# A change to a kernel

A Trainium2 kernel in Tile. Each change is traced through the code before it is run; then its result is given, and at the end why.

## The inputs

From the reference program:

~~~python
kernel_name = 'mk_gps_d2_gnn_r8_e1eda8'
~~~

The reference program's inputs, by name, type and shape:

~~~text
x: float32 [1250, 512]
src: int32 [20000]
dst: int32 [20000]
L0_gnn_W_self: float32 [512, 512]
L0_gnn_W_neigh: float32 [512, 512]
L0_gnn_bias: float32 [512]
L0_gnn_gamma: float32 [512]
L0_gnn_beta: float32 [512]
L0_mix_w: float32 [256, 512]
L0_mix_Wkqv: float32 [512, 1536]
L0_mix_bkqv: float32 [1536]
L0_mix_Wo: float32 [512, 512]
L0_mix_bo: float32 [512]
L0_mix_W1: float32 [512, 512]
L0_mix_b1: float32 [512]
L0_mix_W2: float32 [512, 512]
L0_mix_b2: float32 [512]
L0_mix_g1: float32 [512]
L0_mix_be1: float32 [512]
L0_mix_g2: float32 [512]
L0_mix_be2: float32 [512]
L0_ffn_r_w1: float32 [512, 128]
L0_ffn_r_b1: float32 [128]
L0_ffn_r_w2: float32 [128, 3]
L0_ffn_r_b2: float32 [3]
L0_ffn_wq0: float32 [512, 512]
L0_ffn_wk0: float32 [512, 512]
L0_ffn_wv0: float32 [512, 512]
L0_ffn_wo0: float32 [512, 512]
L0_ffn_wq1: float32 [512, 512]
L0_ffn_wk1: float32 [512, 256]
L0_ffn_wv1: float32 [512, 256]
L0_ffn_wo1: float32 [512, 512]
L0_ffn_wq2: float32 [512, 512]
L0_ffn_wk2: float32 [512, 64]
L0_ffn_wv2: float32 [512, 64]
L0_ffn_wo2: float32 [512, 512]
L1_gnn_eps: float32 []
L1_gnn_W1: float32 [512, 1024]
L1_gnn_b1: float32 [1024]
L1_gnn_g1: float32 [1024]
L1_gnn_be1: float32 [1024]
L1_gnn_W2: float32 [1024, 512]
L1_gnn_b2: float32 [512]
L1_gnn_g2: float32 [512]
L1_gnn_be2: float32 [512]
L1_mix_W_in: float32 [512, 512]
L1_mix_b_in: float32 [512]
L1_mix_Wq: float32 [64, 32]
L1_mix_Wk: float32 [64, 32]
L1_mix_Wv: float32 [64, 64]
L1_mix_W_out: float32 [512, 512]
L1_mix_b_out: float32 [512]
L1_ffn_W_router: float32 [512, 32]
L1_ffn_b_router: float32 [32]
L1_ffn_W_up: float32 [8, 512, 1365]
L1_ffn_b_up: float32 [8, 1365]
L1_ffn_W_down: float32 [32, 1365, 512]
L1_ffn_b_down: float32 [32, 512]
~~~

## The kernel

This version passes the check below. Parts that the changes do not touch are left out, as marked.

~~~python
from contextlib import ExitStack
import concourse.bass as bass
import concourse.tile as tile
from concourse import mybir
from concourse.masks import make_identity
from concourse._compat import with_exitstack
F32 = mybir.dt.float32
BF16 = mybir.dt.bfloat16
I16 = mybir.dt.int16
I32 = mybir.dt.int32
U32 = mybir.dt.uint32
AF = mybir.ActivationFunctionType
ALU = mybir.AluOpType
AX = mybir.AxisListType
PSUM = bass.MemoryType.PSUM
DRAM = bass.MemoryType.DRAM
N = 1250
E = 20000
D = 512
P = 128
TP = 125
NT = N // TP
EC = E // TP
ND = D // P
HEADS = 8
DH = 64
FM = 256
NE = 32
NG = 8
CAP = N // NE
FF = 1365
NF = 11
FT = FF - (NF - 1) * P
SL = 32
CH = EC // NT
SLACK = 3
HN = N // 2
PACK = 4096
CHUNKS = [range(max(0, CH * t - SLACK), min(EC, CH * (t + 1) + SLACK)) for t in range(NT)]
TILES = [[t for t in range(NT) if c in CHUNKS[t]] for c in range(EC)]
assert max(len(c) for c in CHUNKS) * TP < PACK
BLOCKS = [(0, 4), (4, 4), (8, 2)]
VEC = {}
# ... lines 44 to 49 left out
NVEC = sum(w for _, w in VEC.values())
ROWS = {n: i for i, n in enumerate(("gnn_bias", "gnn_gamma", "gnn_beta", "mix_bv", "mix_bo", "mix_b2"))}
@with_exitstack
def kernel_body(ctx: ExitStack, tc: tile.TileContext, t, out):
    nc = tc.nc
    cons = ctx.enter_context(tc.tile_pool(name="cons", bufs=1))
    small = ctx.enter_context(tc.tile_pool(name="small", bufs=4))
    resp = ctx.enter_context(tc.tile_pool(name="resp", bufs=1))
    dramp = ctx.enter_context(tc.tile_pool(name="dramp", bufs=1, space=DRAM))
    w8 = tc.alloc_tile_pool(name="w8", bufs=4)
    xr = resp.tile([TP, NT, D], F32, name="xr")
    for i in range(NT):
        nc.gpsimd.dma_start(xr[:, i, :], t["x"][i * TP:(i + 1) * TP, :])
    early = tc.alloc_tile_pool(name="early", bufs=1)
    ident = cons.tile([P, P], F32, name="ident")
    make_identity(nc, ident)
    ones = cons.tile([P, P], F32, name="ones")
    nc.vector.memset(ones, 1.0)
    neghalf = early.tile([P, FM], F32, name="neghalf")
    nc.vector.memset(neghalf, -0.5)
    eps5 = cons.tile([P, 1], F32, name="eps5")
    nc.vector.memset(eps5, 1e-5)
    iota = early.tile([P, N + 3], I16, name="iota")
    nc.gpsimd.iota(iota, pattern=[[1, N + 3]], base=0, channel_multiplier=0, allow_small_or_imprecise_dtypes=True)
    vec = cons.tile([P, NVEC], F32, name="vec")
    nc.sync.dma_start(vec, t["vec"])
    misc = cons.tile([P, 36], F32, name="misc")
    nc.sync.dma_start(misc, t["misc"].to_broadcast([P, 36]))
    edges = early.tile([TP, 2, EC], F32, name="edges")
    smod = early.tile([TP, EC], F32, name="smod")
    sval = early.tile([TP, EC], F32, name="sval")
    near = early.tile([1, 1], I32, name="near")
    wr = cons.tile([P, ND, NE], F32, name="wr")
    nc.sync.dma_start(wr, t["W_router"].rearrange("(k p) n -> p k n", p=P))
    def v_(name, c, p=P):
        a = VEC[name][0] + c
        return vec[:p, a:a + 1]
    def load_w(ap, name):
        w = w8.tile([P, ND, D], F32, name=name, tag="w8")
        nc.sync.dma_start(w, ap.rearrange("(k p) n -> p k n", p=P))
        return w
    def row(pool, name, tag="row"):
        r = pool.tile([TP, D], F32, name=name, tag=tag)
        nc.sync.dma_start(r, t["rows"][ROWS[name]:ROWS[name] + 1, :].to_broadcast([TP, D]))
        return r
    def stats(src, tiles):
        mv = small.tile([TP, NT, 2], F32, name="mv")
        rs = small.tile([TP, NT], F32, name="rs")
        a, b = tiles[0], tiles[-1] + 1
        for i in tiles:
            st = small.tile([TP, 6], F32, name="st")
            nc.vector.bn_stats(st, src(i))
            nc.vector.bn_aggr(mv[:, i, :], st)
        nc.scalar.activation(rs[:, a:b], mv[:, a:b, 1], AF.Sqrt, bias=eps5[:TP])
        nc.vector.reciprocal(rs[:, a:b], rs[:, a:b])
        return mv, rs
    def norm(dst, src, mv, rs, i):
        nc.vector.tensor_scalar(dst, src, mv[:, i, 0:1], rs[:, i:i + 1], ALU.subtract, ALU.mult)
    def to_T(psum, src, tiles, put):
        for c in range(ND):
            ps = psum.tile([P, 512], F32, name="ps_t", tag="mm")
            for j, i in enumerate(tiles):
                nc.tensor.transpose(ps[:, j * TP:(j + 1) * TP], src(i)[:, c * P:(c + 1) * P], ident[:TP, :TP])
            put(c, ps[:, :len(tiles) * TP])
    def mm_T(psum, w, xT, nk, m, width, put):
        ps = psum.tile([P, 512], F32, name="ps_f", tag="mm")
        for k in range(nk):
            nc.tensor.matmul(ps[:, :width], w(k)[:, m * P:(m + 1) * P], xT(k), start=k == 0, stop=k == nk - 1)
        put(ps[:, :width])
    def mm_N(psum, terms, put, width=D):
        ps = psum.tile([TP, 512], F32, name="ps_n", tag="mm")
        for k, (a, b) in enumerate(terms):
            nc.tensor.matmul(ps[:, :width], a, b, start=k == 0, stop=k == len(terms) - 1)
        put(ps[:, :width])
    def tiles_of(b):
        return list(range(b[0], b[0] + b[1]))
    def span(b):
        return slice(b[0] * TP, (b[0] + b[1]) * TP)
    with ExitStack() as l0:
        bigp = l0.enter_context(tc.tile_pool(name="l0big", bufs=1))
        xn = bigp.tile([TP, NT, D], F32, name="xn")
        mv, rs = stats(lambda i: xr[:, i, :], range(NT))
        for i in range(NT):
            norm(xn[:, i, :], xr[:, i, :], mv, rs, i)
        with tc.tile_pool(name="ed", bufs=1) as ed, tc.tile_pool(name="edps", bufs=1, space=PSUM) as edps:
            eidx = ed.tile([EC // 2, 2, 2, TP], I32, name="eidx")
            for j, n in enumerate(("src", "dst")):
                nc.gpsimd.dma_start(eidx[:, j, :, :], t[n].rearrange("(h c e) -> c h e", h=2, e=TP))
            eflt = ed.tile([EC // 2, 4, TP], F32, name="eflt")
            nc.vector.tensor_copy(eflt, eidx.rearrange("c j h e -> c (j h) e"))
            ps = edps.tile([P, 4, EC // 2], F32, name="ps_e")
# ... lines 141 to 146 left out
            step = ed.tile([TP, 11, CH], F32, name="step")
            nc.gpsimd.iota(step, pattern=[[TP, 11], [0, CH]], base=0, channel_multiplier=0, allow_small_or_imprecise_dtypes=True)
            step = step.rearrange("p a b -> p (a b)")
            over = ed.tile([TP, EC], F32, name="over")
# ... lines 151 to 153 left out
            under = ed.tile([TP, EC], F32, name="under")
# ... lines 155 to 158 left out
            bad = small.tile([TP, 1], F32, name="bad")
            nc.vector.tensor_reduce(bad, over, AX.X, ALU.add)
            ps = edps.tile([P, 512], F32, name="ps_b")
            nc.tensor.matmul(ps[:1, 0:1], bad, ones[:TP, 0:1], start=True, stop=True)
            nc.vector.tensor_scalar(near, ps[:1, 0:1], 0.0, None, ALU.is_equal)
        with ExitStack() as mx:
            big = mx.enter_context(tc.tile_pool(name="mxbig", bufs=1))
            blk = mx.enter_context(tc.tile_pool(name="mxblk", bufs=2))
            psum = mx.enter_context(tc.tile_pool(name="mxps", bufs=8, space=PSUM))
            wk = load_w(t["mix_Wkqv"][:, 0:D], "wk")
            wT = big.tile([P, ND, FM], F32, name="wT")
# ... lines 170 to 176 left out
            x2T = big.tile([P, ND, N], F32, name="x2T")
            mv2, rs2 = stats(lambda i: xn[:, i, :], range(NT))
            for b in BLOCKS:
                x2 = blk.tile([TP, 4, D], F32, name="x2")
                for i in tiles_of(b):
                    norm(x2[:, i - b[0], :], xn[:, i, :], mv2, rs2, i)
                def put(c, ps):
                    nc.vector.tensor_scalar(x2T[:, c, span(b)], ps, v_("mix_g1", c), v_("mix_be1", c), ALU.mult, ALU.add)
                to_T(psum, lambda i: x2[:, i - b[0], :], tiles_of(b), put)
            kp = big.tile([TP, NT, FM], F32, name="kp")
            qpT = big.tile([P, 2, N], F32, name="qpT")
            vn = big.tile([TP, NT, D], F32, name="vn")
            def project(w, bias, b):
                a = blk.tile([P, ND, 500], F32, name="kq")
                a2 = blk.tile([P, ND, 500], F32, name="kq2")
                width = b[1] * TP
                for m in range(ND):
                    def put(ps):
                        nc.vector.tensor_scalar(a[:, m, :width], ps, v_(bias, m), None, ALU.add)
                        nc.scalar.activation(a2[:, m, :width], ps, AF.Square, bias=v_(bias, m))
                    mm_T(psum, lambda k: w[:, k, :], lambda k: x2T[:, k, span(b)], ND, m, width, put)
                return a, a2
# ... lines 199 to 215 left out
            for b in BLOCKS:
                qT, q2T = project(wq, "mix_bq", b)
                width = b[1] * TP
                for m in range(2):
                    ps = psum.tile([P, 512], F32, name="ps_q", tag="mm")
# ... lines 221 to 226 left out
            ksum = big.tile([P, 2, P], F32, name="ksum")
            kv = big.tile([P, 2, D], F32, name="kv")
            for m in range(2):
                ps = psum.tile([P, 512], F32, name="ps_ks", tag="mm")
# ... lines 231 to 233 left out
                ps = psum.tile([P, 512], F32, name="ps_kv", tag="mm")
# ... lines 235 to 239 left out
            for b in BLOCKS:
                width = b[1] * TP
                ps = psum.tile([P, 512], F32, name="ps_d", tag="mm")
                for m in range(2):
                    nc.tensor.matmul(ps[:, :width], ksum[:, m, :], qpT[:, m, span(b)], start=m == 0, stop=m == 1)
                rd = blk.tile([P, 500], F32, name="rd")
                nc.vector.tensor_scalar(rd[:, :width], ps[:, :width], 1e-8, None, ALU.add)
                nc.vector.reciprocal(rd[:, :width], rd[:, :width])
                yT = blk.tile([P, ND, 500], F32, name="yT", tag="kq")
# ... lines 249 to 260 left out
            for b in BLOCKS:
                width = b[1] * TP
                h = blk.tile([TP, 4, D], F32, name="h", tag="x2")
                hT = blk.tile([P, ND, 500], F32, name="hT", tag="kq2")
                for i in tiles_of(b):
                    norm(h[:, i - b[0], :], vn[:, i, :], mv3, rs3, i)
                def put(c, ps):
                    nc.vector.tensor_scalar(hT[:, c, :width], ps, v_("mix_g2", c), v_("mix_be2", c), ALU.mult, ALU.add)
                to_T(psum, lambda i: h[:, i - b[0], :], tiles_of(b), put)
                gT = blk.tile([P, ND, 500], F32, name="gT", tag="kq")
# ... lines 271 to 275 left out
                for i in tiles_of(b):
                    s = slice((i - b[0]) * TP, (i - b[0] + 1) * TP)
                    nc.gpsimd.tensor_tensor(vn[:, i, :], vn[:, i, :], b2, ALU.add)
                    def put(ps):
                        nc.vector.tensor_add(vn[:, i, :], ps, vn[:, i, :])
                        nc.gpsimd.tensor_tensor(xr[:, i, :], xr[:, i, :], vn[:, i, :], ALU.add)
                    mm_N(psum, [(gT[:, k, s], w2[:, k, :]) for k in range(ND)], put)
        atp = tc.alloc_tile_pool(name="atp", bufs=1, side="right")
        AT = atp.tile([TP, NT, N], F32, name="AT")
# ... lines 285 to 287 left out
        with tc.If(flag == 1) as cmp:
            with tc.tile_pool(name="ohs", bufs=32) as oh, tc.tile_pool(name="dec", bufs=2) as dec, \
                    tc.tile_pool(name="ohps", bufs=2, space=PSUM) as ohps, tc.tile_pool(name="otps", bufs=4, space=PSUM) as otps:
                rows_of = {}
                def one_hot(c):
                    os = oh.tile([TP, HN], BF16, name="os")
                    nc.vector.tensor_scalar(os, iota[:TP, :HN], smod[:, c:c + 1], sval[:, c:c + 1], ALU.is_equal, ALU.mult)
                    a, n = TILES[c][0] * TP, len(TILES[c])
                    od = oh.tile([TP, 2 * TP + 3], BF16, name="od")
                    nc.vector.tensor_scalar(
                        od[:, :n * TP + 3], iota[:TP, a:a + n * TP + 3], edges[:, 1, c:c + 1], None, ALU.is_equal
                    )
                    return os, od
                for d in range(NT):
                    ps = ohps.tile([P, 2, 512], F32, name="ps_a")
# ... lines 303 to 311 left out
                    A = dec.tile([TP, N], F32, name="A")
                    for n, (x, y) in enumerate(((0, 313), (313, HN))):
                        v, lo, hi = ps[:TP, n, :y - x], A[:, x:y], A[:, HN + x:HN + y]
                        nc.vector.tensor_scalar(hi, v, -0.34 * PACK, 1.0 / PACK, ALU.add, ALU.mult)
                        nc.vector.tensor_scalar(hi, hi, 12582912.0, 12582912.0, ALU.add, ALU.subtract)
                        nc.vector.scalar_tensor_tensor(lo, hi, -float(PACK), v, op0=ALU.mult, op1=ALU.add)
                    for b in BLOCKS:
                        pt = otps.tile([TP, 4, TP], F32, name="ps_at")
                        for i in tiles_of(b):
                            nc.tensor.transpose(pt[:, i - b[0], :], A[:, i * TP:(i + 1) * TP], ident[:TP, :TP])
                        nc.scalar.copy(AT[:, b[0]:b[0] + b[1], d * TP:(d + 1) * TP], pt[:, :b[1], :])
        with cmp.Else():
            with tc.tile_pool(name="oh", bufs=6) as oh, tc.tile_pool(name="ohpg", bufs=2, space=PSUM) as ohps:
                for q in range(NT // 2):
                    pss = [ohps.tile([TP, 3, 512], F32, name=f"ps_a{j}", bufs=1) for j in range(2)]
                    for c in range(EC):
                        os = oh.tile([TP, 2 * TP], BF16, name="osg")
                        od = oh.tile([TP, N], BF16, name="odg")
                        nc.vector.tensor_scalar(
                            os, iota[:TP, q * 2 * TP:(q + 1) * 2 * TP], edges[:, 0, c:c + 1], None, ALU.is_equal
                        )
                        nc.vector.tensor_scalar(od, iota[:TP, :N], edges[:, 1, c:c + 1], None, ALU.is_equal)
                        for j in range(2):
                            for n, b in enumerate(BLOCKS):
                                nc.tensor.matmul(
                                    pss[j][:, n, :b[1] * TP], os[:, j * TP:(j + 1) * TP], od[:, span(b)],
                                    start=c == 0, stop=c == EC - 1,
                                )
                    for j in range(2):
                        for n, b in enumerate(BLOCKS):
                            nc.scalar.copy(AT[:, 2 * q + j, span(b)], pss[j][:, n, :b[1] * TP])
        with ExitStack() as gn:
            big = gn.enter_context(tc.tile_pool(name="gnbig", bufs=1))
            blk = gn.enter_context(tc.tile_pool(name="gnblk", bufs=2))
            psum = gn.enter_context(tc.tile_pool(name="gnps", bufs=8, space=PSUM))
# ... lines 347 to 349 left out
            xnT = big.tile([P, ND, N], F32, name="xnT")
            for b in BLOCKS:
                to_T(psum, lambda i: xn[:, i, :], tiles_of(b), lambda c, ps: nc.any.tensor_copy(xnT[:, c, span(b)], ps))
            for b in BLOCKS:
                width = b[1] * TP
                ps = psum.tile([P, 512], F32, name="ps_g", tag="mm")
                for i in range(NT):
                    nc.tensor.matmul(ps[:, :width], ones[:TP, :], AT[:, i, span(b)], start=i == 0, stop=i == NT - 1)
                rdeg = blk.tile([P, 500], F32, name="rdeg")
                nc.vector.tensor_scalar(rdeg[:, :width], ps[:, :width], 1.0, None, ALU.max)
                nc.vector.reciprocal(rdeg[:, :width], rdeg[:, :width])
                nmT = blk.tile([P, ND, 500], F32, name="nmT")
                for m in range(ND):
                    mm_T(
                        psum, lambda k: xn[:, k, :], lambda k: AT[:, k, span(b)], NT, m, width,
                        lambda ps: nc.vector.tensor_mul(nmT[:, m, :width], ps, rdeg[:, :width]),
                    )
                h = blk.tile([TP, 4, D], F32, name="hg")
                for i in tiles_of(b):
                    s = slice((i - b[0]) * TP, (i - b[0] + 1) * TP)
                    mm_N(
                        psum,
# ... lines 372 to 382 left out
    early.release()
    with ExitStack() as at:
        qkv = at.enter_context(tc.tile_pool(name="qkv", bufs=1))
        qT = qkv.tile([P, ND, N], F32, name="qT")
        kT = qkv.tile([P, ND, N], F32, name="kT")
        vn = qkv.tile([TP, NT, D], F32, name="va")
        with ExitStack() as rt:
            big = rt.enter_context(tc.tile_pool(name="rtbig", bufs=1))
            tmp = rt.enter_context(tc.tile_pool(name="rttmp", bufs=2))
            psum = rt.enter_context(tc.tile_pool(name="rtps", bufs=8, space=PSUM))
            rw1 = big.tile([P, ND, P], F32, name="rw1")
            nc.sync.dma_start(rw1, t["r_w1"].rearrange("(k p) n -> p k n", p=P))
            rw2 = big.tile([P, 3], F32, name="rw2")
            nc.sync.dma_start(rw2, t["r_w2"])
            rowid = big.tile([P, ND], F32, name="rowid")
            nc.gpsimd.iota(rowid, pattern=[[P, ND]], base=0, channel_multiplier=1, allow_small_or_imprecise_dtypes=True)
            xaT = big.tile([P, ND, N], F32, name="xaT")
            mv, rs = stats(lambda i: xr[:, i, :], range(NT))
            for b in BLOCKS:
                xa = {i: tmp.tile([TP, D], F32, name="xa", bufs=6) for i in tiles_of(b)}
                for i in tiles_of(b):
                    norm(xa[i], xr[:, i, :], mv, rs, i)
                to_T(
                    psum, lambda i: xa[i], tiles_of(b),
                    lambda c, ps: nc.any.tensor_copy(xaT[:, c, span(b)], ps),
                )
            mean = big.tile([P, ND], F32, name="mean")
            nc.vector.tensor_reduce(mean, xaT, AX.X, ALU.add)
            nc.vector.tensor_scalar(mean, mean, 1.0 / N, None, ALU.mult)
            ps = psum.tile([P, 512], F32, name="ps_r", tag="mm")
            for k in range(ND):
                nc.tensor.matmul(ps[:, 0:1], rw1[:, k, :], mean[:, k:k + 1], start=k == 0, stop=k == ND - 1)
            hid = big.tile([P, 1], F32, name="hid")
            nc.scalar.activation(hid, ps[:, 0:1], AF.Relu, bias=v_("r_b1", 0))
            hidb = big.tile([P, P], F32, name="hidb")
            nc.vector.tensor_scalar(hidb, ones, hid, None, ALU.mult)
            ps = psum.tile([P, 512], F32, name="ps_l", tag="mm")
            nc.tensor.matmul(ps[:, 0:3], hidb, rw2, start=True, stop=True)
            lg = big.tile([P, 3], F32, name="lg")
            nc.vector.tensor_add(lg, ps[:, 0:3], misc[:, 0:3])
            top = big.tile([P, 1], F32, name="top")
            nc.vector.tensor_reduce(top, lg, AX.X, ALU.max)
            is_ = big.tile([P, 2], F32, name="is_")
            nc.vector.tensor_scalar(is_, lg[:, 0:2], top, None, ALU.is_equal)
            sel = big.tile([P, 2], F32, name="sel")
            nc.vector.tensor_scalar(sel[:, 0:1], is_[:, 0:1], -1.0, 1.0, ALU.mult, ALU.add)
            nc.vector.tensor_scalar(sel[:, 1:2], is_[:, 1:2], -1.0, 2.0, ALU.mult, ALU.add)
            pick = big.tile([P, 1], F32, name="pick")
            nc.vector.tensor_scalar(pick, sel[:, 0:1], sel[:, 1:2], float(D), ALU.mult, ALU.mult)
            rows = big.tile([P, ND], I32, name="rows")
            nc.vector.tensor_scalar(rows, rowid, pick, None, ALU.add)
            wa = {}
            for n in ("wq", "wk", "wv", "wo"):
                wa[n] = w8.tile([P, ND, D], F32, name="a_" + n, tag="w8")
                for k in range(ND):
                    nc.gpsimd.indirect_dma_start(
                        out=wa[n][:, k, :], out_offset=None, in_=t[n],
                        in_offset=bass.IndirectOffsetOnAxis(ap=rows[:, k:k + 1], axis=0),
                    )
            for n, dst in (("wk", kT), ("wq", qT)):
                for b in BLOCKS:
                    for m in range(ND):
                        mm_T(
                            psum, lambda k: wa[n][:, k, :], lambda k: xaT[:, k, span(b)], ND, m, b[1] * TP,
                            lambda ps: nc.any.tensor_copy(dst[:, m, span(b)], ps),
                        )
            for i in range(NT):
                mm_N(
                    psum, [(xaT[:, k, i * TP:(i + 1) * TP], wa["wv"][:, k, :]) for k in range(ND)],
                    lambda ps: nc.any.tensor_copy(vn[:, i, :], ps),
                )
        with ExitStack() as sm:
            pp = sm.enter_context(tc.tile_pool(name="pp", bufs=3))
            ptp = sm.enter_context(tc.tile_pool(name="ptp", bufs=2))
            psc = sm.enter_context(tc.tile_pool(name="psc", bufs=2, space=PSUM))
            ppt = sm.enter_context(tc.tile_pool(name="ppt", bufs=2, space=PSUM))
            SCALE = DH ** -0.5
            for h in range(HEADS):
                c, p0 = h // 2, (h % 2) * DH
                hp = slice(p0, p0 + DH)
                for g in range(NT // 2):
                    probs = []
                    for i in (2 * g, 2 * g + 1):
                        sc = psc.tile([TP, 3, 512], F32, name="sc")
                        for n, b in enumerate(BLOCKS):
                            nc.tensor.matmul(
                                sc[:, n, :b[1] * TP], qT[hp, c, i * TP:(i + 1) * TP], kT[hp, c, span(b)],
                                start=True, stop=True,
                            )
                        nm = small.tile([TP, 2], F32, name="nm")
                        nc.vector.tensor_reduce(nm[:, 0:1], sc[:, 0:2, :500], AX.XY, ALU.max, negate=True)
                        nc.vector.tensor_reduce(nm[:, 1:2], sc[:, 2, :250], AX.X, ALU.max, negate=True)
                        nb = small.tile([TP, 1], F32, name="nb")
                        nc.vector.tensor_scalar(nb, nm[:, 0:1], nm[:, 1:2], SCALE, ALU.min, ALU.mult)
                        pr = pp.tile([TP, N], F32, name="pr")
                        sums = small.tile([TP, 2], F32, name="sums")
                        nc.scalar.activation(
                            pr[:, 0:1000].rearrange("p (a b) -> p a b", a=2), sc[:, 0:2, :500], AF.Exp,
                            bias=nb, scale=SCALE, accum_out=sums[:, 0:1],
                        )
                        nc.scalar.activation(pr[:, 1000:N], sc[:, 2, :250], AF.Exp, bias=nb, scale=SCALE, accum_out=sums[:, 1:2])
                        ri = small.tile([TP, 1], F32, name="ri")
                        nc.vector.tensor_add(ri, sums[:, 0:1], sums[:, 1:2])
                        nc.vector.reciprocal(ri, ri)
                        nc.vector.tensor_scalar(pr, pr, ri, None, ALU.mult)
                        probs.append(pr)
                    pT = ptp.tile([TP, NT, 2 * TP], F32, name="pT")
                    for k in range(0, NT, 2):
                        ps = ppt.tile([P, 2, 2 * TP], F32, name="ps_p", tag="pt")
                        for kk in range(2):
                            for j in range(2):
                                nc.tensor.transpose(
                                    ps[:TP, kk, j * TP:(j + 1) * TP], probs[j][:, (k + kk) * TP:(k + kk + 1) * TP], ident[:TP, :TP]
                                )
                        nc.any.tensor_copy(pT[:, k:k + 2, :], ps[:TP])
                    ps = ppt.tile([P, 2, 2 * TP], F32, name="ps_o", tag="pt")
                    for k in range(NT):
                        nc.tensor.matmul(
                            ps[hp, 0, :], vn[:, k, h * DH:(h + 1) * DH], pT[:, k, :], start=k == 0, stop=k == NT - 1
                        )
                    nc.any.tensor_copy(qT[hp, c, g * 2 * TP:(g + 1) * 2 * TP], ps[hp, 0, :])
        with tc.tile_pool(name="aops", bufs=4, space=PSUM) as psum:
            for i in range(NT):
                mm_N(
                    psum, [(qT[:, k, i * TP:(i + 1) * TP], wa["wo"][:, k, :]) for k in range(ND)],
                    lambda ps: nc.vector.tensor_add(xr[:, i, :], ps, xr[:, i, :]),
                )
    LOADS = [w for g in range(NG) for w in [("up", g)] + [("down", 4 * g + j) for j in range(4)]]
    FIRST, SECOND = 2, 4
    pools, expw = [], {}
    def load(n):
        while len(expw) < min(n, len(LOADS)):
            k = len(expw)
            pool = pools[0 if k % (FIRST + SECOND) < FIRST else 1]
            kind, j = LOADS[k]
            w = pool.tile([P, NF * D], F32, name="expw", tag="expw")
            if kind == "up":
                w = w[:, :ND * FF].rearrange("p (k f) -> p k f", k=ND)
                nc.sync.dma_start(w, t["W_up"][j].rearrange("(k p) f -> p k f", p=P))
            else:
                w = w.rearrange("p (k h) -> p k h", k=NF)
                nc.sync.dma_start(w, t["W_down"][j].rearrange("(k p) h -> p k h", p=P))
            expw[kind, j] = w
    with ExitStack() as l1:
        bigp = l1.enter_context(tc.tile_pool(name="l1big", bufs=1))
        psum = l1.enter_context(tc.tile_pool(name="l1ps", bufs=8, space=PSUM))
        xT = bigp.tile([P, ND, N], F32, name="xT")
        hT = bigp.tile([P, ND, N], F32, name="hT1")
        with tc.tile_pool(name="xn3p", bufs=1) as xp:
            xn = xp.tile([TP, NT, D], F32, name="xn3")
            mv, rs = stats(lambda i: xr[:, i, :], range(NT))
            w1 = [load_w(t["l1_W1"][:, j * D:(j + 1) * D], f"l1w1{j}") for j in range(2)]
            w2 = [load_w(t["l1_W2"][j * D:(j + 1) * D, :], f"l1w2{j}") for j in range(2)]
            for b in BLOCKS:
                for i in tiles_of(b):
                    norm(xn[:, i, :], xr[:, i, :], mv, rs, i)
                to_T(psum, lambda i: xn[:, i, :], tiles_of(b), lambda c, ps: nc.any.tensor_copy(xT[:, c, span(b)], ps))
            eps1 = small.tile([P, 1], F32, name="eps1")
            nc.vector.tensor_scalar(eps1, misc[:, 35:36], 1.0, None, ALU.add)
            for b in BLOCKS:
                for m in range(ND):
                    mm_T(
                        psum, lambda k: xn[:, k, :], lambda k: AT[:, k, span(b)], NT, m, b[1] * TP,
                        lambda ps: nc.vector.scalar_tensor_tensor(
                            hT[:, m, span(b)], xT[:, m, span(b)], eps1, ps, op0=ALU.mult, op1=ALU.add
                        ),
                    )
        atp.release()
        pools.append(ctx.enter_context(tc.tile_pool(name="expa", bufs=FIRST, side="right", reuse_waits="tile")))
        load(FIRST)
        def batch_norm_relu(dst, z, g, be):
            st = small.tile([P, 3, 6], F32, name="bst")
            for n, b in enumerate(BLOCKS):
                nc.vector.bn_stats(st[:, n, :], z[:, span(b)])
            mv = small.tile([P, 2], F32, name="bmv")
            nc.vector.bn_aggr(mv, st)
            sc = small.tile([P, 2], F32, name="bsc")
            nc.scalar.activation(sc[:, 0:1], mv[:, 1:2], AF.Sqrt, bias=eps5)
            nc.vector.reciprocal(sc[:, 0:1], sc[:, 0:1])
            nc.vector.tensor_mul(sc[:, 0:1], sc[:, 0:1], g)
            nc.vector.tensor_scalar(dst, z, mv[:, 0:1], sc[:, 0:1], ALU.subtract, ALU.mult)
            nc.scalar.activation(dst, dst, AF.Relu, bias=be)
        zp = l1.enter_context(tc.tile_pool(name="zp", bufs=1))
        zT = zp.tile([P, 2 * ND, N], F32, name="zT")
        for m in range(2 * ND):
            for b in BLOCKS:
                mm_T(
                    psum, lambda k: w1[m // ND][:, k, :], lambda k: hT[:, k, span(b)], ND, m % ND, b[1] * TP,
                    lambda ps: nc.scalar.activation(zT[:, m, span(b)], ps, AF.Identity, bias=v_("b1", m)),
                )
            batch_norm_relu(zT[:, m, :], zT[:, m, :], v_("g1", m), v_("be1", m))
        gT = hT
        for m in range(ND):
            for b in BLOCKS:
                mm_T(
                    psum, lambda k: w2[k // ND][:, k % ND, :], lambda k: zT[:, k, span(b)], 2 * ND, m, b[1] * TP,
                    lambda ps: nc.scalar.activation(gT[:, m, span(b)], ps, AF.Identity, bias=v_("b2", m)),
                )
            batch_norm_relu(gT[:, m, :], gT[:, m, :], v_("g2", m), v_("be2", m))
            nc.gpsimd.tensor_tensor(gT[:, m, :], gT[:, m, :], xT[:, m, :], ALU.add)
        with ExitStack() as sa:
            big = sa.enter_context(tc.tile_pool(name="sabig", bufs=1))
            blk = sa.enter_context(tc.tile_pool(name="sablk", bufs=2))
            win = load_w(t["l1_W_in"], "win")
            wout = load_w(t["l1_W_out"], "wout")
            bq = big.tile([P, 2 * SL], F32, name="bq")
            bk = big.tile([P, 2 * SL], F32, name="bk")
            bvv = big.tile([P, P], F32, name="bvv")
            for w, n, width in ((bq, "l1_Wq", SL), (bk, "l1_Wk", SL), (bvv, "l1_Wv", DH)):
                nc.vector.memset(w, 0.0)
                for j in range(2):
                    nc.sync.dma_start(w[j * DH:(j + 1) * DH, j * width:(j + 1) * width], t[n])
            xmT = zT[:, 0:ND, :]
            kn = zT[:TP, ND:2 * ND, :].rearrange("p a b -> p (a b)")[:, :NT * 2 * P].rearrange("p (a b) -> p a b", a=NT)
            qsT, kes = xT[:, 0:2, :], xT[:, 2:4, :]
            for b in BLOCKS:
                for m in range(ND):
                    mm_T(
# ... lines 601 to 603 left out
            rsum = big.tile([P, 2], F32, name="rsum")
            for j in range(2):
                ke = kes[:, j, :]
                for b in BLOCKS:
                    ps = psum.tile([P, 512], F32, name="ps_k", tag="mm")
# ... lines 609 to 613 left out
                nm = small.tile([P, 1], F32, name="knm")
                nc.vector.tensor_reduce(nm, ke, AX.X, ALU.max, negate=True)
                nc.scalar.activation(ke, ke, AF.Exp, bias=nm, accum_out=rsum[:, j:j + 1])
                for b in BLOCKS:
                    ps = psum.tile([TP, 512], F32, name="ps_kt", tag="mm")
# ... lines 619 to 624 left out
            vn = big.tile([TP, NT, D], F32, name="vs")
            for i in range(NT):
                s = slice(i * TP, (i + 1) * TP)
                pq = psum.tile([TP, 8, SL], F32, name="ps_q1", tag="mm")
                pv = psum.tile([TP, 512], F32, name="ps_v1", tag="mm")
# ... lines 630 to 634 left out
                mq = small.tile([TP, 8, 1], F32, name="mq")
                nc.vector.tensor_reduce(mq[:, :, 0], pq, AX.X, ALU.max)
                qe = blk.tile([TP, 8, SL], F32, name="qe")
# ... lines 638 to 642 left out
                ps = psum.tile([P, 2, TP], F32, name="ps_qt", tag="mm")
# ... lines 644 to 646 left out
            kvb = big.tile([P, 2, 256], F32, name="kvb")
            nc.vector.memset(kvb, 0.0)
            for j in range(2):
                ps = psum.tile([P, 512], F32, name="ps_kv1", tag="mm")
# ... lines 651 to 657 left out
            for b in BLOCKS:
                width = b[1] * TP
                qkvT = w8.tile([P, ND, D], F32, name="qkvT", tag="w8")
                for m in range(ND):
                    j, r = m // 2, slice((m % 2) * DH, (m % 2 + 1) * DH)
                    ps = psum.tile([P, 512], F32, name="ps_qk", tag="mm")
# ... lines 664 to 674 left out
                for i in tiles_of(b):
                    ps = psum.tile([TP, 512], F32, name="ps_x", tag="mm")
# ... lines 677 to 681 left out
    pools.append(ctx.enter_context(tc.tile_pool(name="expb", bufs=SECOND, reuse_waits="tile")))
    psum = ctx.enter_context(tc.tile_pool(name="mops", bufs=8, space=PSUM))
    load(FIRST + SECOND)
    moe = ctx.enter_context(tc.tile_pool(name="moe", bufs=1))
    sidx = moe.tile([40, NE], I32, name="sidx")
    pgat = moe.tile([P, NE // 2], F32, name="pgat")
    gidx = moe.tile([P, NE // 2], I32, name="gidx")
    xd = dramp.tile([N, D], F32, name="xd")
    with ExitStack() as ro:
        big = ro.enter_context(tc.tile_pool(name="robig", bufs=1))
        blk = ro.enter_context(tc.tile_pool(name="roblk", bufs=2))
        xf = xr
        pT = big.tile([NE, N], F32, name="probT")
        mv, rs = stats(lambda i: xr[:, i, :], range(NT))
        for b in BLOCKS:
            xfT = blk.tile([P, ND, 500], F32, name="xfT")
# ... lines 698 to 704 left out
            ps2 = psum.tile([NE, 512], F32, name="ps_pt", tag="mm")
            for i in tiles_of(b):
                s = slice((i - b[0]) * TP, (i - b[0] + 1) * TP)
                pr = small.tile([TP, NE], F32, name="rpr")
# ... lines 709 to 712 left out
                nm = small.tile([TP, 1], F32, name="rnm")
                nc.vector.tensor_reduce(nm, pr, AX.X, ALU.max, negate=True)
                su = small.tile([TP, 1], F32, name="rsu")
# ... lines 716 to 720 left out
        top = big.tile([NE, 40], F32, name="topv")
        tix = big.tile([NE, 40], U32, name="topi")
# ... lines 723 to 727 left out
        lay = big.tile([NE, 2, P], F32, name="lay")
# ... lines 729 to 732 left out
        ps = psum.tile([P, 2, NE // 2, 2], F32, name="ps_lay", tag="mm")
# ... lines 734 to 740 left out
    tokp = ctx.enter_context(tc.tile_pool(name="tokp", bufs=2))
    onep = ctx.enter_context(tc.tile_pool(name="onep", bufs=4))
    def tokens(g):
        tT = tokp.tile([P, ND, 4, CAP], F32, name="tT")
        for a in range(2):
            tok = tokp.tile([P, D], F32, name="tok")
# ... lines 747 to 750 left out
            ps = psum.tile([P, ND, 2, 64], F32, name="ps_tok", tag="mm")
# ... lines 752 to 756 left out
    for g in range(NG):
        tT = tokens(g)
        wu = expw["up", g]
        act = tokp.tile([P, NF, 4 * CAP], F32, name="act")
        nc.gpsimd.memset(act[64:, NF - 1, :], 1.0)
        for f in range(NF):
            fw = P if f < NF - 1 else FT
            ps = psum.tile([P, 512], F32, name="ps_up", tag="mm")
# ... lines 765 to 771 left out
        for a in range(2):
            pair = 2 * g + a
            wgt = onep.tile([P, D], F32, name="wgt")
            ps = psum.tile([P, 512], F32, name="ps_dn", tag="mm")
# ... lines 776 to 782 left out
            for j in range(2):
# ... lines 784 to 788 left out
                )
def _layout(np, a):
    f = np.float32
    def cols(v):
        v = np.asarray(v, f).reshape(-1)
        return v.reshape(-1, P).T
# ... lines 795 to 809 left out
    down[:, FF] = a["L1_ffn_b_down"]
    def heads(n):
        ws = [np.asarray(a[f"L0_ffn_{n}{i}"]) for i in range(3)]
        ws = [np.repeat(w.reshape(D, -1, DH), D // w.shape[1], axis=1).reshape(D, D) for w in ws]
        return np.concatenate(ws)
# ... lines 815 to 830 left out
def kernel(**inputs):
# ... lines 832 to 836 left out
    for name, a in _layout(np, inputs).items():
        a = np.ascontiguousarray(a)
        arrays[f"in_{name}"] = a
        aps[name] = nc.dram_tensor(f"in_{name}", a.shape, mybir.dt.from_np(a.dtype), kind="ExternalInput").ap()
    out = nc.dram_tensor("out_x", (N, D), F32, kind="ExternalOutput").ap()
# ... lines 842 to 846 left out
~~~

## The check

Each version is built for the chip and then run in the instruction-level simulator with its race detector on. The run must end, and the outputs must be finite and agree with the reference within bounds. A version can fail by a data race, a semaphore race, a deadlock, NaN or inf, wrong values, a read of memory that it has not written, or a refusal by the build. The simulator fills memory that was never written with NaN and refuses most reads of bytes that still belong to an earlier tile. Tile gives a tile its slot at its first write; tiles of one tag take their slots in the order in which the code first writes them, while other ready work may be reordered; a deadlock over slots is found when the kernel is built.

## Change 1, to the kernel above

~~~diff
--- before.py
+++ after.py
@@ -57,6 +57,7 @@
     resp = ctx.enter_context(tc.tile_pool(name="resp", bufs=1))
     dramp = ctx.enter_context(tc.tile_pool(name="dramp", bufs=1, space=DRAM))
     w8 = tc.alloc_tile_pool(name="w8", bufs=4)
+    atd = dramp.tile([N, N], F32, name="atd")
     xr = resp.tile([TP, NT, D], F32, name="xr")
     for i in range(NT):
         nc.gpsimd.dma_start(xr[:, i, :], t["x"][i * TP:(i + 1) * TP, :])
@@ -380,6 +381,9 @@
                     nc.vector.tensor_mul(hi, hi, gg)
                     nc.gpsimd.tensor_tensor(hi, hi, ge, ALU.add)
                     nc.gpsimd.tensor_tensor(xr[:, i, :], xr[:, i, :], hi, ALU.add)
+        for i in range(NT):
+            nc.sync.dma_start(atd[i * TP:(i + 1) * TP, :], AT[:, i, :])
+        atp.release()
     early.release()
     with ExitStack() as at:
         qkv = at.enter_context(tc.tile_pool(name="qkv", bufs=1))
@@ -439,68 +443,128 @@
                         out=wa[n][:, k, :], out_offset=None, in_=t[n],
                         in_offset=bass.IndirectOffsetOnAxis(ap=rows[:, k:k + 1], axis=0),
                     )
+            SCALE = DH ** -0.5
             for n, dst in (("wk", kT), ("wq", qT)):
                 for b in BLOCKS:
                     for m in range(ND):
-                        mm_T(
-                            psum, lambda k: wa[n][:, k, :], lambda k: xaT[:, k, span(b)], ND, m, b[1] * TP,
-                            lambda ps: nc.any.tensor_copy(dst[:, m, span(b)], ps),
-                        )
+                        def put(ps):
+                            if n == "wq":
+                                nc.scalar.activation(dst[:, m, span(b)], ps, AF.Copy, scale=SCALE)
+                            else:
+                                nc.any.tensor_copy(dst[:, m, span(b)], ps)
+                        mm_T(psum, lambda k: wa[n][:, k, :], lambda k: xaT[:, k, span(b)], ND, m, b[1] * TP, put)
             for i in range(NT):
                 mm_N(
                     psum, [(xaT[:, k, i * TP:(i + 1) * TP], wa["wv"][:, k, :]) for k in range(ND)],
                     lambda ps: nc.any.tensor_copy(vn[:, i, :], ps),
                 )
         with ExitStack() as sm:
-            pp = sm.enter_context(tc.tile_pool(name="pp", bufs=3))
-            ptp = sm.enter_context(tc.tile_pool(name="ptp", bufs=2))
-            psc = sm.enter_context(tc.tile_pool(name="psc", bufs=2, space=PSUM))
+            pp = sm.enter_context(tc.tile_pool(name="pp", bufs=8))
+            ptp = sm.enter_context(tc.tile_pool(name="ptp", bufs=4))
+            nrm = sm.enter_context(tc.tile_pool(name="nrm", bufs=2))
+            psc = sm.enter_context(tc.tile_pool(name="psc", bufs=1, space=PSUM))
             ppt = sm.enter_context(tc.tile_pool(name="ppt", bufs=2, space=PSUM))
-            SCALE = DH ** -0.5
-            for h in range(HEADS):
-                c, p0 = h // 2, (h % 2) * DH
-                hp = slice(p0, p0 + DH)
-                for g in range(NT // 2):
-                    probs = []
-                    for i in (2 * g, 2 * g + 1):
-                        sc = psc.tile([TP, 3, 512], F32, name="sc")
-                        for n, b in enumerate(BLOCKS):
+            ppo = sm.enter_context(tc.tile_pool(name="ppo", bufs=1, space=PSUM))
+            W = 2560
+            E1 = N - 2 * 512
+            PIECES = ((0, 0, 512), (1, E1, E1 + 512), (0, 512, 1024), (1, E1 + 512, N), (1, 0, E1), (0, 1024, N))
+            OFF = (0, W - N)
+            G = NT // 2
+            steps = [(g, c) for g in range(G) for c in range(HEADS // 2)]
+            live = {}
+            class Step:
+                def __init__(self, g, c):
+                    self.g, self.c = g, c
+                    self.sums = small.tile([TP, 2, 2], F32, name="sums")
+                    self.pr = {}
+                    self.pT = [None, None]
+            def half(n, j):
+                new, mid, old = (live.get(n - i) for i in range(3))
+                if new:
+                    i = 2 * new.g + j
+                    sc = psc.tile([TP, W], F32, name="sc")
+                def score(pieces):
+                    if not new:
+                        return
+                    for e, a, b in pieces:
+                        r = slice(e * DH, (e + 1) * DH)
+                        nc.tensor.matmul(
+                            sc[:, OFF[e] + a:OFF[e] + b], qT[r, new.c, i * TP:(i + 1) * TP], kT[r, new.c, a:b],
+                            start=True, stop=True,
+                        )
+                if mid:
+                    pT = mid.pT[j] = ptp.tile([TP, NT, 2 * TP], F32, name="pT")
+                def turn(k):
+                    if not mid and (k or not new):
+                        return None
+                    ps = ppt.tile([P, 2, 2 * TP], F32, name="ps_p", tag="pt")
+                    if not mid:
+                        nc.tensor.transpose(ps[:, 0, :P], ident, ident)
+                        return None
+                    for kk in range(2):
+                        for q in range(2):
+                            nc.tensor.transpose(
+                                ps[:TP, kk, q * TP:(q + 1) * TP],
+                                mid.pr[q, j][:, (2 * k + kk) * TP:(2 * k + kk + 1) * TP], ident[:TP, :TP],
+                            )
+                    return ps
+                def put(copy, k, ps):
+                    if mid:
+                        copy(pT[:, 2 * k:2 * k + 2, :], ps[:TP])
+                def value(ks):
+                    if not old:
+                        return
+                    if ks[0] == 0 and not j:
+                        old.o = ppo.tile([P, 2 * TP], F32, name="ps_o")
+                    for k in (5 * j + x for x in ks):
+                        for e in range(2):
+                            h = 2 * old.c + e
                             nc.tensor.matmul(
-                                sc[:, n, :b[1] * TP], qT[hp, c, i * TP:(i + 1) * TP], kT[hp, c, span(b)],
-                                start=True, stop=True,
+                                old.o[e * DH:(e + 1) * DH, :], vn[:, k, h * DH:(h + 1) * DH], old.pT[e][:, k, :],
+                                start=k == 0, stop=k == NT - 1,
                             )
-                        nm = small.tile([TP, 2], F32, name="nm")
-                        nc.vector.tensor_reduce(nm[:, 0:1], sc[:, 0:2, :500], AX.XY, ALU.max, negate=True)
-                        nc.vector.tensor_reduce(nm[:, 1:2], sc[:, 2, :250], AX.X, ALU.max, negate=True)
-                        nb = small.tile([TP, 1], F32, name="nb")
-                        nc.vector.tensor_scalar(nb, nm[:, 0:1], nm[:, 1:2], SCALE, ALU.min, ALU.mult)
-                        pr = pp.tile([TP, N], F32, name="pr")
-                        sums = small.tile([TP, 2], F32, name="sums")
-                        nc.scalar.activation(
-                            pr[:, 0:1000].rearrange("p (a b) -> p a b", a=2), sc[:, 0:2, :500], AF.Exp,
-                            bias=nb, scale=SCALE, accum_out=sums[:, 0:1],
-                        )
-                        nc.scalar.activation(pr[:, 1000:N], sc[:, 2, :250], AF.Exp, bias=nb, scale=SCALE, accum_out=sums[:, 1:2])
-                        ri = small.tile([TP, 1], F32, name="ri")
-                        nc.vector.tensor_add(ri, sums[:, 0:1], sums[:, 1:2])
-                        nc.vector.reciprocal(ri, ri)
-                        nc.vector.tensor_scalar(pr, pr, ri, None, ALU.mult)
-                        probs.append(pr)
-                    pT = ptp.tile([TP, NT, 2 * TP], F32, name="pT")
-                    for k in range(0, NT, 2):
-                        ps = ppt.tile([P, 2, 2 * TP], F32, name="ps_p", tag="pt")
-                        for kk in range(2):
-                            for j in range(2):
-                                nc.tensor.transpose(
-                                    ps[:TP, kk, j * TP:(j + 1) * TP], probs[j][:, (k + kk) * TP:(k + kk + 1) * TP], ident[:TP, :TP]
-                                )
-                        nc.any.tensor_copy(pT[:, k:k + 2, :], ps[:TP])
-                    ps = ppt.tile([P, 2, 2 * TP], F32, name="ps_o", tag="pt")
-                    for k in range(NT):
-                        nc.tensor.matmul(
-                            ps[hp, 0, :], vn[:, k, h * DH:(h + 1) * DH], pT[:, k, :], start=k == 0, stop=k == NT - 1
-                        )
-                    nc.any.tensor_copy(qT[hp, c, g * 2 * TP:(g + 1) * 2 * TP], ps[hp, 0, :])
+                def softmax(e):
+                    pr = new.pr[j, e] = pp.tile([TP, N], F32, name="pr")
+                    nc.scalar.activation(
+                        pr, sc[:, OFF[e]:OFF[e] + N], AF.Exp, bias=nm[:, e:e + 1], accum_out=new.sums[:, j, e:e + 1]
+                    )
+                score(PIECES[:5])
+                put(nc.scalar.copy, 0, turn(0))
+                put(nc.scalar.copy, 1, turn(1))
+                score(PIECES[5:])
+                if new:
+                    nm = small.tile([TP, 2], F32, name="nm")
+                    for e in (1, 0):
+                        nc.vector.tensor_reduce(nm[:, e:e + 1], sc[:, OFF[e]:OFF[e] + N], AX.X, ALU.max, negate=True)
+                        softmax(e)
+                value((0,))
+                put(nc.vector.tensor_copy, 2, turn(2))
+                value((1, 2, 3))
+                put(nc.vector.tensor_copy, 3, turn(3))
+                value((4,))
+                put(nc.vector.tensor_copy, 4, turn(4))
+                if old and j == 0:
+                    rs = nrm.tile([TP, 2, 2], F32, name="rsm")
+                    nc.vector.reciprocal(rs, old.sums)
+                    ps = ppt.tile([P, 2, 2 * TP], F32, name="ps_rs", tag="pt")
+                    for q in range(2):
+                        for e in range(2):
+                            rb = nrm.tile([TP, DH], F32, name="rb", bufs=4)
+                            nc.vector.tensor_scalar(rb, ones[:TP, :DH], rs[:, q, e:e + 1], None, ALU.mult)
+                            nc.tensor.matmul(
+                                ps[e * DH:(e + 1) * DH, 0, q * TP:(q + 1) * TP], rb, ident[:TP, :TP], start=True, stop=True
+                            )
+                    old.rT = nrm.tile([P, 2 * TP], F32, name="rT")
+                    nc.scalar.copy(old.rT, ps[:, 0, :])
+                if old and j == 1:
+                    nc.vector.tensor_mul(qT[:, old.c, old.g * 2 * TP:(old.g + 1) * 2 * TP], old.o, old.rT)
+            with tc.manual_schedule(engines={mybir.EngineType.PE, mybir.EngineType.Activation, mybir.EngineType.DVE}):
+                for n in range(len(steps) + 2):
+                    if n < len(steps):
+                        live[n] = Step(*steps[n])
+                    for j in range(2):
+                        half(n, j)
+                    live.pop(n - 2, None)
         with tc.tile_pool(name="aops", bufs=4, space=PSUM) as psum:
             for i in range(NT):
                 mm_N(
@@ -528,6 +592,10 @@
         psum = l1.enter_context(tc.tile_pool(name="l1ps", bufs=8, space=PSUM))
         xT = bigp.tile([P, ND, N], F32, name="xT")
         hT = bigp.tile([P, ND, N], F32, name="hT1")
+        atp = tc.alloc_tile_pool(name="atp2", bufs=1, side="right")
+        AT = atp.tile([TP, NT, N], F32, name="AT1")
+        for i in range(NT):
+            nc.sync.dma_start(AT[:, i, :], atd[i * TP:(i + 1) * TP, :])
         with tc.tile_pool(name="xn3p", bufs=1) as xp:
             xn = xp.tile([TP, NT, D], F32, name="xn3")
             mv, rs = stats(lambda i: xr[:, i, :], range(NT))
~~~

### Trace

1. Hunks in order.
- H1 adds the DRAM tile `atd` [1250, 1250] F32.
- H2 stores `AT[:, i, :]` to `atd` on `nc.sync`, then calls `atp.release()` before `early.release()`.
- H3a moves `SCALE` into the `wq` evacuation (`AF.Copy, scale=SCALE`).
- H3b sets new pools: `pp` 8, `ptp` 4, `nrm` 2; PSUM `psc` 1 of [125, 2560], `ppt` 2, `ppo` 1.
- H3c replaces the head loop with a three-stage pipeline (`new`, `mid`, `old`) under `tc.manual_schedule`. Tags: `sums`, `nm`, `sc`, `pr`, `pT`, `pt`, `ps_o`, `rsm`, `rb`, `rT`.
- H4 adds pool `atp2` and tile `AT1`, reloaded from `atd`. The later `atp.release()` now frees `atp2`.

2. H1, H2, H4. Rows `i*125:(i+1)*125` for i = 0..9 cover all 1250 rows on both the store and the load. `atd` is a pool tile, so its read after write is tracked as for `xd`. `AT` is fully written in either branch before the store. `atp` is the only right-side pool when released, and `atp2` is released before `expa` opens on the right. Layer 1 holds the same 50000 bytes as before.

3. H3a. `qT` becomes q/8. `nm` is the negated maximum of already scaled scores, and `Exp` takes `bias=nm` with no scale. That equals the old `SCALE*(s - max)`. ScalarE may read PSUM, and the scale is an immediate.

4. PSUM space. `sc` is 2560×4 = 10240 bytes, 5 banks. `pt` is 500×4 = 2000 bytes, one bank each, so 2 banks. `ps_o` is 1000 bytes, one bank. The total is 8 of 8, and `rtps` is closed by then.

5. SBUF per partition in the attention stage: `xr` 20480, `w8` 32768, `qkv` 20000+20000+20480 = 60480, `pp` 8×5000 = 40000, `ptp` 4×10000 = 40000, `nrm` about 3100, `cons` and `small` about 5300. The sum is near 202000 against about 212992 usable, more than 5 KiB clear. It fits only because H2 removed `AT`.

6. Score pieces. `E1` = 226 and `OFF` = (0, 1310).
- (0,0,512): columns 0–512, bank 0.
- (1,226,738): 1536–2048, bank 3.
- (0,512,1024): bank 1.
- (1,738,1250): 2048–2560, bank 4.
- (1,0,226): 1310–1536, bank 2.
- (0,1024,1250): 1024–1250, bank 2.

No piece crosses a bank, and both heads cover 0..1250. Columns 1250–1310 are never written and never read. The second `start=True` in bank 2 clears bits, not data, and nothing accumulates there.

7. Row tiles in `sc`. Head e=0 uses partitions 0–63 and e=1 uses 64–127, so these are different row tiles. The Trainium skill, "PSUM — Partial Sum Buffer", says different row tiles must not write one bank at once and that software must separate them. Tile gives two TensorE instructions queue order only. Neighbouring pieces alternate banks 0, 3, 1, 4, 2, so the first five do not collide. Do pieces 5 (e=1) and 6 (e=0), both in bank 2, overlap?
- With `mid` present, eight transposes of 125 rows from `turn(0)` and `turn(1)` lie between them.
- At n=0, `turn(0)` issues `nc.tensor.transpose(ps[:, 0, :P], ident, ident)`, one 128-row instruction.
- Across halves, piece 1 of the next `sc` waits for the slot release, which follows both `Exp` reads.

The Trainium skill, "TensorE: Matmul & The Clock Gate", states that matmuls start and end in program order and that tiles overlap when row groups differ. The separator occupies the row groups of both pieces, so piece 6 cannot run beside piece 5 through it. No semaphore stands here, so whether the detector accepts this separator stays a residual risk.

8. The n=0 tile `ps_p` is written and never read. It takes a `pt` slot, and its release depends on the transpose alone. `put` does nothing when `mid` is None. `turn(1..4)` returns None at n=0.

9. Slot `pr`, 8 slots. Step s writes four tiles during n=s, in the order (0,1), (0,0), (1,1), (1,0). During n=s+1, half j reads `pr[q, j]`.
- n=0 takes slots 1–4 and n=1 takes slots 5–8.
- All of step 0's reads end in half(1,1).
- n=2 writes into slots freed by instructions earlier in program order.

At most 8 are live, so no cycle forms.

10. Slot `pT`, 4 slots. Step s writes `pT[0]` and `pT[1]` in n=s+1, and both are read through half(s+2,1), since `value` loops over both e. Live during n=2: step 0's two and step 1's two. In half(3,0) the new tile needs step 0's slot, last read in half(2,1). The count is exactly 4.

11. Slot `sums`, `small` bufs 4. It is written in n=s and read in half(s+2,0), so 3 are live. All four entries `[j, e]` are written by `accum_out` before `reciprocal(rs, old.sums)`. `nm[:, e]` is written just before `softmax(e)`, and the closure sees that binding.

12. Slots `pt`, `sc`, `ps_o`. Each `turn(k)` is followed in program order by its copy, so a third `pt` tile waits only on earlier work. `sc` for the next half waits on `Exp` of this half, which needs only earlier work. `ps_o` is allocated at `ks[0] == 0 and not j`, and its predecessor was read by `tensor_mul` in the previous half. With each engine in program order and every release earlier in that order, no deadlock follows.

13. Value matmuls. k runs 0–4 at j=0 and 5–9 at j=1, with `start` at 0 and `stop` at 9. Outputs go to partitions 0–63 and 64–127 of one bank, which are different quadrants, so e=1's `start` leaves e=0's bits alone. Both use rows 0–124, so they are column tiles. `pT[e][:, k, q*125...]` holds keys of tile k against queries of tile 2g+q, all ten k written by `put` 0..4.

14. Normaliser. `rb[p, d]` = `rs[p, q, e]`, and `rb.T @ ident` gives out[d, p'] = `rs[p', q, e]` at partitions e·64.., columns q·125.. . All four blocks of `ps[:, 0, :]` are written before the copy. `sums[:, j, e]` is indexed by query tile then head, matching `rs[:, q, e]`. `tensor_mul` has one PSUM input, `old.o`.

15. In-place `qT`. Step (g, c) overwrites `qT[:, c, g*250:(g+1)*250]`, which only its own scores read, two trips earlier. Last trips: n=20 has `mid`=19 and `old`=18, and n=21 has `old`=19 alone. `live.pop(n - 2)` runs after both halves. All 20 blocks are written before `wo` reads them.

16. The operands of `tensor_reduce` and `Exp` span 1250 columns across three banks. The Trainium skill, "Advanced Engine Details and Errata", allows one instruction to read several banks on trn2. Both heads share bank 2, where Tile serialises VectorE against ScalarE within a tensor.

17. Weighing. No fault is certain on the printed lines. Slot counts are tight but sufficient, and space and values check out. The riskiest new access is the pair of bank-2 writes from different row tiles. It is closed by the transposes between `score(PIECES[:5])` and `score(PIECES[5:])`, and at n=0 by `nc.tensor.transpose(ps[:, 0, :P], ident, ident)`. A bank conflict there ranks first among possible faults, and a build refusal second. The forecast is a pass.

Verdict before the run: it passes the check (chance of passing: 66 in 100).

### Result

The version failed with a data race.

~~~text
PsumBankConflict: PSUM bank conflict (core 0): PE WRITE(sc_11506) and the earlier PE WRITE(sc_11506) both use PSUM bank 2, partitions 0-31, and nothing orders them: the earlier instruction is PE instruction #1959 and engine PE is only synchronized with PE instructions through #1954. PSUM collision: two Tensor Engine matmuls from different row tiles (stationary operands at SBUF partitions 64 and 0, tiling mode 64x128) write the same PSUM bank quadrant (partitions 0-124 and 0-124) without ordering. The PE array runs different row tiles of one tiling mode concurrently; on trn2 this is NRT error 1004 (PSUM_COLLISION) at 4 or more fp32 columns per matmul and silently wrong sums at 1-2 columns.
Prior Instruction I-11511 :  PE Matmult out=[dt.float32@sc_11506_set+1310:[[2560, 125], [1, 226]]] in=[dt.float32@kT_11063_set+320000:[[5000, 64], [1, 226]], dt.float32@qT_11062_set+320000:[[5000, 64], [1, 125]]] start_tensor_calc=True stop_tensor_calc=True tile_size=(64, 128) tile_position=(64, 0) 
Current Instruction I-11514 :  PE Matmult out=[dt.float32@sc_11506_set+1024:[[2560, 125], [1, 226]]] in=[dt.float32@kT_11063_set+1024:[[5000, 64], [1, 226]], dt.float32@qT_11062_set:[[5000, 64], [1, 125]]] start_tensor_calc=True stop_tensor_calc=True tile_size=(64, 128) tile_position=(0, 0)  update:S[PE_49]+=7
~~~

## Trying a fix

Step 7's residual risk occurred. I-11511 (`sc` from 1310, row 64) and I-11514 (from 1024, row 0) share bank 2; PE is synchronized through #1954, not #1959. The n=0 identity transpose supplies no wait. Issuing piece 6 after VectorE reduces head 1 supplies one on every trip, without a ninth bank.

~~~diff
--- before.py
+++ after.py
@@ -532,9 +532,10 @@
                 put(nc.scalar.copy, 0, turn(0))
                 put(nc.scalar.copy, 1, turn(1))
-                score(PIECES[5:])
                 if new:
                     nm = small.tile([TP, 2], F32, name="nm")
                     for e in (1, 0):
                         nc.vector.tensor_reduce(nm[:, e:e + 1], sc[:, OFF[e]:OFF[e] + N], AX.X, ALU.max, negate=True)
+                        if e == 1:
+                            score(PIECES[5:])
                         softmax(e)
                 value((0,))
~~~

Head 1's `tensor_reduce` waits for piece 5, and Tile serialises piece 6 behind that read because both use bank 2 of `sc`. The two waits form a chain from PE through VectorE back to PE. Head 0's reduction still follows piece 6. No tile or slot is added, and the reduction needs only earlier work, so no deadlock appears. The risks are a dependency tracked more finely than by bank, and a later fault that the first one hid. Chance of passing: 80 in 100.

The patched version passed the check.

The run confirms that the chain through `tensor_reduce` orders pieces 5 and 6 for the detector in every half with `new`; the patched version was not run on a chip. The patch cures the fault. Piece 6 now waits for head 1's reduction; before, that reduction, which reads bank 2, waited for piece 6. Head 1's `Exp`, which reads bank 2 too, follows piece 6 in both versions. The identity transpose at n=0 stays, though its result is never read, and could be removed.

## Why change 1 failed

The deciding rule is in the Trainium skill, "PSUM — Partial Sum Buffer": different row tiles must not write one bank at once, and software must synchronise them. Queue order does not count as that ordering.

Before the change each `sc` tile held the scores of one head, so all its matmuls came from one row tile. Its blocks began on bank borders, and a later head reached the same slot only after the reads of the earlier tile had released it.

An overlap would give error 1004 on a chip at 226 columns. No run on a chip is shown.

The trace in hindsight. Step 7 found the exact pair and closed it wrongly: "The separator occupies the row groups of both pieces, so piece 6 cannot run beside piece 5 through it." The page it cites gives program order of starts and ends. That a full-array instruction drains an earlier tile before a later one begins was assumed.

The same step had written "queue order only" and "No semaphore stands here". Together with the rule that software must synchronise row tiles, those lines already described the failure. The transpose reads only `ident` and writes `ps_p`, so it shares no tile with piece 5.

The first bullet leaned on eight transposes in the same way; the failing run stopped before it reached those halves. Step 17 repeated the false closure, and its second candidate, a build refusal, did not arise. Steps 4, 6, 9 and 10, on banks, pieces and slots, hold and were not where the forecast failed.

To carry over. When a change packs outputs of matmuls from different row tiles (operands at partitions 0 and 64) into one PSUM tile, list the pieces from different row tiles of one tiling mode that share a bank and a 32-partition quadrant, and find a semaphore chain or an explicit drain between each such pair. Other TensorE matmuls or transposes issued between them do not by themselves count as that ordering.
